# Second network's head attention: result formed directly in node-major layout, with the copy and transpose back removed and the semaphores, statistics slots and setup buffer rearranged to match

A Trainium2 kernel in raw Bass, reviewed for correctness before it was run.

## The reference

~~~python
import numpy as np
import jax
import jax.numpy as jnp
def _softmax(x, axis=-1):
    return jax.nn.softmax(x, axis=axis)
def _gelu(x):
    return jax.nn.gelu(x, approximate=True)
def _silu(x):
    return jax.nn.silu(x)
def _sigmoid(x):
    return jax.nn.sigmoid(x)
def _layernorm(x, axis=-1, eps=1e-05):
    m = jnp.mean(x, axis=axis, keepdims=True)
    v = jnp.var(x, axis=axis, keepdims=True)
    return (x - m) / jnp.sqrt(v + eps)
def _scatter_add(tgt, idx, src, axis=0):
    return tgt.at[idx].add(src)
def _segment_sum(src, seg, n):
    return jax.ops.segment_sum(src, seg, n)
kernel_name = 'mk_adj_resnorm_d2_adj_r2_2bbd15'
def setup_inputs(seed: int=0):
    np.random.seed(seed)
    _w = jnp.asarray
    def _rec_inputs():
        import jax
        import jax.numpy as jnp
        _gk = jax.random.key(seed)
        x = -0.0002928 + 1 * jax.random.normal(jax.random.fold_in(_gk, 1), (16, 512, 256), jnp.float32)
        _w = (1.0 + jnp.arange(512, dtype=jnp.float32)) ** (-0.5)
        _w = _w / _w.mean()
        _pij = jnp.clip(0.00390625 * _w[:, None] * _w[None, :], 0.0, 1.0)
        _a = jax.random.uniform(jax.random.fold_in(_gk, 2), (16, 512, 512)) < _pij
        adj = _a.astype(jnp.int32)
        return (x, adj)
    x, adj = _rec_inputs()
    def _L0_gnn_setup():
        import jax, jax.numpy as jnp
        import numpy as np
        L = 3
        D = 256
        B, N = (8, 512)
        EPS = 1e-05
        def layernorm(x, gamma, beta):
            mu = jnp.mean(x, axis=-1, keepdims=True)
            var = jnp.var(x, axis=-1, keepdims=True)
            return (x - mu) * jax.lax.rsqrt(var + EPS) * gamma + beta
        key = jax.random.key(seed)
        ks = jax.random.split(key, 12)
        s = 1.0 / np.sqrt(D)
        node_features = jax.random.normal(ks[0], (B, N, D), dtype=jnp.float32)
        adjacency_matrix = jax.random.randint(ks[1], (B, N, N), 0, 2, dtype=jnp.int32)
        return {'node_features': node_features, 'adjacency_matrix': adjacency_matrix, 'attn_w': jax.random.normal(ks[2], (L, 2 * D), dtype=jnp.float32) * (1.0 / np.sqrt(2 * D)), 'attn_b': jax.random.normal(ks[3], (L,), dtype=jnp.float32) * 0.01, 'W1': jax.random.normal(ks[4], (L, D, 4 * D), dtype=jnp.float32) * s, 'b1': jnp.zeros((L, 4 * D), dtype=jnp.float32), 'W2': jax.random.normal(ks[5], (L, 4 * D, D), dtype=jnp.float32) * (1.0 / np.sqrt(4 * D)), 'b2': jnp.zeros((L, D), dtype=jnp.float32), 'g1': jnp.ones((L, D), dtype=jnp.float32), 'beta1': jnp.zeros((L, D), dtype=jnp.float32), 'g2': jnp.ones((L, D), dtype=jnp.float32), 'beta2': jnp.zeros((L, D), dtype=jnp.float32)}
    _L0_gnn_all = _L0_gnn_setup()
    _L0_gnn_in = {k: v for k, v in _L0_gnn_all.items() if k in ('attn_w', 'attn_b', 'W1', 'b1', 'W2', 'b2', 'g1', 'beta1', 'g2', 'beta2')}
    del _L0_gnn_all
    def _L1_gnn_setup():
        import jax, jax.numpy as jnp
        import numpy as np
        NEG_INF = -1e+30
        NEG_SLOPE = 0.2
        key = jax.random.key(seed)
        k1, k2, k3, k4, k5 = jax.random.split(key, 5)
        B, N, D, H = (2, 1024, 256, 8)
        k = D // H
        return {'x': jax.random.normal(k1, (B, N, D), dtype=jnp.float32), 'A': jax.random.randint(k2, (B, N, N), 0, 2, dtype=jnp.int32), 'W_proj': jax.random.normal(k3, (D, D), dtype=jnp.float32) * (1.0 / np.sqrt(D)), 'W_att': jax.random.normal(k4, (H, 2 * k), dtype=jnp.float32) * (1.0 / np.sqrt(2 * k)), 'b_att': jax.random.normal(k5, (H,), dtype=jnp.float32) * 0.01}
    _L1_gnn_all = _L1_gnn_setup()
    _L1_gnn_in = {k: v for k, v in _L1_gnn_all.items() if k in ('W_proj', 'W_att', 'b_att')}
    del _L1_gnn_all
    return {'x': x, 'adj': adj, 'L0_gnn_attn_w': _L0_gnn_in['attn_w'], 'L0_gnn_attn_b': _L0_gnn_in['attn_b'], 'L0_gnn_W1': _L0_gnn_in['W1'], 'L0_gnn_b1': _L0_gnn_in['b1'], 'L0_gnn_W2': _L0_gnn_in['W2'], 'L0_gnn_b2': _L0_gnn_in['b2'], 'L0_gnn_g1': _L0_gnn_in['g1'], 'L0_gnn_beta1': _L0_gnn_in['beta1'], 'L0_gnn_g2': _L0_gnn_in['g2'], 'L0_gnn_beta2': _L0_gnn_in['beta2'], 'L1_gnn_W_proj': _L1_gnn_in['W_proj'], 'L1_gnn_W_att': _L1_gnn_in['W_att'], 'L1_gnn_b_att': _L1_gnn_in['b_att']}
def reference(x, adj, L0_gnn_attn_w, L0_gnn_attn_b, L0_gnn_W1, L0_gnn_b1, L0_gnn_W2, L0_gnn_b2, L0_gnn_g1, L0_gnn_beta1, L0_gnn_g2, L0_gnn_beta2, L1_gnn_W_proj, L1_gnn_W_att, L1_gnn_b_att):
    import jax
    import jax.numpy as jnp
    def _L0_gnn_ref(node_features, adjacency_matrix, attn_w, attn_b, W1, b1, W2, b2, g1, beta1, g2, beta2):
        import jax, jax.numpy as jnp
        import numpy as np
        L = 3
        D = 256
        B, N = (8, 512)
        EPS = 1e-05
        def layernorm(x, gamma, beta):
            mu = jnp.mean(x, axis=-1, keepdims=True)
            var = jnp.var(x, axis=-1, keepdims=True)
            return (x - mu) * jax.lax.rsqrt(var + EPS) * gamma + beta
        n = adjacency_matrix.shape[-1]
        mask = adjacency_matrix.astype(jnp.float32) + jnp.eye(n, dtype=jnp.float32) > 0
        x = node_features
        d = x.shape[-1]
        for l in range(attn_w.shape[0]):
            si = x @ attn_w[l, :d]
            sj = x @ attn_w[l, d:]
            scores = si[:, :, None] + sj[:, None, :] + attn_b[l]
            scores = jnp.where(scores >= 0, scores, 0.2 * scores)
            scores = jnp.where(mask, scores, -jnp.inf)
            attn = jax.nn.softmax(scores, axis=-1)
            agg = jnp.einsum('bij,bjd->bid', attn, x)
            h = layernorm(x + agg, g1[l], beta1[l])
            ff = jax.nn.gelu(h @ W1[l] + b1[l], approximate=False) @ W2[l] + b2[l]
            x = layernorm(h + ff, g2[l], beta2[l])
        return x
    def _L1_gnn_ref(x, A, W_proj, W_att, b_att):
        import jax, jax.numpy as jnp
        import numpy as np
        NEG_INF = -1e+30
        NEG_SLOPE = 0.2
        B, N, _ = x.shape
        H, two_k = W_att.shape
        k = two_k // 2
        xp = jnp.einsum('bnd,do->bno', x, W_proj)
        xh = xp.reshape(B, N, H, k).transpose(0, 2, 1, 3)
        a_src = jnp.einsum('bhnk,hk->bhn', xh, W_att[:, :k])
        a_dst = jnp.einsum('bhnk,hk->bhn', xh, W_att[:, k:])
        scores = a_src[:, :, :, None] + a_dst[:, :, None, :] + b_att[None, :, None, None]
        scores = jax.nn.leaky_relu(scores, negative_slope=NEG_SLOPE)
        mask = (A > 0)[:, None, :, :]
        scores = jnp.where(mask, scores, NEG_INF)
        att = jax.nn.softmax(scores, axis=-1)
        out = jax.nn.relu(jnp.einsum('bhij,bhjk->bhik', att, xh))
        return out.transpose(0, 2, 1, 3).reshape(B, N, H * k)
    x = _layernorm(x + _L0_gnn_ref(x, adj, L0_gnn_attn_w, L0_gnn_attn_b, L0_gnn_W1, L0_gnn_b1, L0_gnn_W2, L0_gnn_b2, L0_gnn_g1, L0_gnn_beta1, L0_gnn_g2, L0_gnn_beta2), axis=-1)
    x = _layernorm(x + _L1_gnn_ref(x, adj, L1_gnn_W_proj, L1_gnn_W_att, L1_gnn_b_att), axis=-1)
    return x
_drawn_inputs = setup_inputs
def setup_inputs(seed=0):
    import zlib
    import numpy as np
    out = dict(_drawn_inputs(seed))
    spreads = {'L0_gnn_b1': (0.0, 0.1),
     'L0_gnn_b2': (0.0, 0.1),
     'L0_gnn_g1': (1.0, 0.2),
     'L0_gnn_beta1': (0.0, 0.1),
     'L0_gnn_g2': (1.0, 0.2),
     'L0_gnn_beta2': (0.0, 0.1)}
    factors = {'L0_gnn_attn_b': 64.0, 'L1_gnn_b_att': 64.0}
    for name, (base, spread) in spreads.items():
        noise = np.random.default_rng([zlib.crc32(name.encode()), seed]).standard_normal(out[name].shape)
        drawn = base * np.exp(spread * noise) if base else spread * noise
        out[name] = jnp.asarray(drawn.astype(out[name].dtype))
    for name, factor in factors.items():
        out[name] = (out[name] * factor).astype(out[name].dtype)
    return out
~~~

## The kernel before

This version passed the check below.

Parts that the change does not touch are left out, as marked.

~~~python
from contextlib import ExitStack
import concourse.bass as bass
from concourse import mybir
F32 = mybir.dt.float32
BF16 = mybir.dt.bfloat16
I32 = mybir.dt.int32
ALU = mybir.AluOpType
ACT = mybir.ActivationFunctionType
AX = mybir.AxisListType
RMAX = bass.bass_isa.ReduceOp.max
P = 128
GRAPHS, N, D = 16, 512, 256
LAYERS, FF, HEADS, HD = 3, 1024, 8, 32
T = N // P
DT = D // P
FT = FF // P
PAIRS = GRAPHS // 2
SLOTS = 2 * LAYERS
EPS = 1e-5
SLOPE = 0.2
BIG = float(2 ** 100)
HEADS_IN_SLOT = [3, 3, 2, 3, 3, 2]
BANKS = 2
PARTS = 2
UNITS = SLOTS + 2 * HEADS
DVE_STEPS = SLOTS * (2 + 3 + 1 + 1 + 2 + T) + 2 * HEADS * 3 + 2 * (1 + 2 + 4) + 2 * (3 + 2)
ATTENDED, RESIDUAL, FED, LAST = range(4)
COLS = LAYERS * (2 * DT + FT)
CONSTS = 13
GAIN = dict(
    trow=UNITS, ttr=UNITS, rcol=UNITS, rrow=2 * UNITS, exp=2 * UNITS, max=2 * UNITS, prob=2 * UNITS,
    av0=SLOTS * T, av0e=SLOTS * T, hT=SLOTS * DT, hTe=SLOTS * DT, ff1=SLOTS * FT, gelu=SLOTS * FT,
    ff2=SLOTS * PARTS, ff2e=SLOTS * PARTS, hn=SLOTS, hres=SLOTS, x=SLOTS, st=SLOTS,
    av1=2 * HEADS, oT=2 * HEADS, back=2 * HEADS, av1e=2 * HEADS, x1T=2 * DT, x1Te=2 * DT, proj=2 * T, xpe=2 * T,
    tneg=2, tall=2, mprep=2, empty=2, m1=2, mT=2 * T, mTe=2 * T, x1=2, out=2, ve=2 * SLOTS + 4, rstd=2 * SLOTS + 4, shift=SLOTS + 2, hmul=SLOTS,
    xin0=16, xin1=16, x0r=32, adj=32, l1ld=64, scrn=32, scrt=32, outst=32, dch=DVE_STEPS,
)
START = dict(av1e=1, outst=16)
class Counts:
    def __init__(self):
        self.n, self.turn, self.value = {name: START.get(name, 0) for name in GAIN}, None, 0
    def skip(self, name, k=1):
        self.n[name] += k
    def __call__(self, name, k=1):
        self.n[name] += k
        return self.n[name] if self.turn is None else self.turn * GAIN[name] + self.n[name]
    def due(self, name, k=1, count=True):
        self.value = self(name, k)
        n = self.n[name]
# ... lines 50 to 65 left out
def slot_of(k):
    nxt = (k + 1) % SLOTS
    return (k % 2, k // 2), (nxt % 2, nxt // 2)
def late_of(k, l1):
    return heads_of(k - 1, l1)[1:] if k % LAYERS else []
def heads_of(k, l1):
# ... lines 72 to 75 left out
def build(nc, x, adj, attn_w, attn_b, w1, b1, w2, b2, g1, beta1, g2, beta2, w_proj, w_att, b_att, out,
          scr_n, scr_t):
    ctx = ExitStack()
    with ctx:
        def sb(name, shape, dt=F32):
            return ctx.enter_context(nc.sbuf_tensor(name, shape, dt))
        def pb(name, shape, dt=F32):
            return ctx.enter_context(nc.psum_tensor(name, shape, dt))
        w1_sb = sb("w1_sb", [P, LAYERS, DT, FF])
        w2_sb = sb("w2_sb", [P, LAYERS, FT, D])
        wp_sb = sb("wp_sb", [P, DT, D + 2 * HEADS])
        cols = sb("cols", [P, COLS])
        g1_col = cols[:, 0:LAYERS * DT].rearrange("p (l t) -> p l t", l=LAYERS)
        be1_col = cols[:, LAYERS * DT:2 * LAYERS * DT].rearrange("p (l t) -> p l t", l=LAYERS)
        b1_col = cols[:, 2 * LAYERS * DT:].rearrange("p (l t) -> p l t", l=LAYERS)
        g1_row = sb("g1_row", [P, LAYERS, D])
        be1_row = sb("be1_row", [P, LAYERS, D])
        g2_row = sb("g2_row", [P, LAYERS, D])
        be2_row = sb("be2_row", [P, LAYERS, D])
        aw_row = sb("aw_row", [P, LAYERS, 2, D])
        ab_row = sb("ab_row", [P, LAYERS])
        ba_row = sb("ba_row", [P, HEADS])
# ... lines 98 to 101 left out
        xs = [sb(f"xs{s}", [P, T, D + 1]) for s in range(2)]
        mask_n = [sb(f"mask_n{s}", [P, T, N], BF16) for s in range(2)]
        mask_t = [sb(f"mask_t{s}", [P, T, N], BF16) for s in range(2)]
        hT = sb("hT", [P, DT, N])
        G = sb("G", [P, FT, N])
        y_att = sb("y_att", [P, T, D])
        col_rows = y_att[0:COLS, 1, 0:P]
        y_ffn = sb("y_ffn", [P, T, D])
        x0r = sb("x0r", [P, T, D])
        adj_sb = sb("adj_sb", [P, T, N], I32)
        m0 = sb("m0", [P, T, N], BF16)
        m1 = sb("m1", [P, T, N], BF16)
        dge = sb("dge", [P, T, P], BF16)
        diag = sb("diag", [P, T, P], BF16)
        t1_tmp = sb("t1_tmp", [P, T, N], BF16)
        l1n = sb("l1n", [P, T, N], BF16)
        l1t = sb("l1t", [P, T, N], BF16)
        l1x = [sb(f"l1x{s}", [P, T, D]) for s in range(2)]
        oT = sb("oT", [HD + 1, N])
        xp = sb("xp", [P, T, HEADS, HD + 1])
        o1 = sb("o1", [P, T, D])
        outb = sb("outb", [P, T, D])
        prob0 = sb("prob0", [P, T, N])
        prob1 = [sb(f"prob1_{k}", [P, T, N]) for k in range(2)]
        e2 = sb("e2", [P, 2, T // 2, N])
        junk = sb("junk", [P, T, N], BF16)
# ... lines 128 to 139 left out
        rcol = [sb(f"rcol{k}", [P, 2, T]) for k in range(2)]
        rec0 = sb("rec0", [P, T])
        rec = sb("rec", [P, T])
        rmax = sb("rmax", [P, T])
        stats = sb("stats", [P, T, 6])
        mv = sb("mv", [P, T, 2])
        veps, rstd = ([sb(f"{name}{i}", [P, T]) for i in range(4)] for name in ("veps", "rstd"))
        nmean, shift = ([sb(f"{name}{i}", [P, T]) for i in range(2)] for name in ("nmean", "shift"))
        ffn = [pb(f"ffn{i}", [P, N]) for i in range(BANKS)]
        trow = pb("trow", [P, N])
        rrow = [pb(f"rrow{i}", [P, N]) for i in range(2)]
        av0 = [pb(f"av0_{i}", [P, N]) for i in range(BANKS)]
        av1 = pb("av1", [P, N])
        mT_ps = [b[:, :].bitcast(BF16).rearrange("p (m t i) -> p m t i", m=2, t=T) for b in av0]
        av1_h = av1[:, 0:T * (HD + 1)].rearrange("p (t k) -> p t k", t=T)
        x1T = prob1[0][:, 0:DT, :]
        def sem(name):
            return ctx.enter_context(nc.semaphore(name))
        s_const, s_wts, s_setup, s_init, s_idn = sem("const"), sem("wts"), sem("setup"), sem("init"), sem("idn")
        s_colT, s_cols = sem("colT"), sem("cols")
        s_xin = [sem("xin0"), sem("xin1")]
        s_x0r, s_adj, s_l1ld = sem("x0r"), sem("adj"), sem("l1ld")
        s_scrn, s_scrt, s_outst = sem("scrn"), sem("scrt"), sem("outst")
        s_empty, s_m1, s_mprep, s_mT, s_mTe = sem("empty"), sem("m1"), sem("mprep"), sem("mT"), sem("mTe")
        s_st, s_trow, s_ttr, s_rcol, s_rrow = sem("st"), sem("trow"), sem("ttr"), sem("rcol"), sem("rrow")
        s_exp, s_max, s_prob = sem("exp"), sem("max"), sem("prob")
        s_av0, s_av0e = sem("av0"), sem("av0e")
        s_av1, s_oT, s_back, s_av1e = sem("av1"), sem("oT"), sem("back"), sem("av1e")
        s_ve, s_rstd, s_shift = sem("ve"), sem("rstd"), sem("shift")
        s_hn, s_hT, s_hTe, s_ff1, s_gelu = sem("hn"), sem("hT"), sem("hTe"), sem("ff1"), sem("gelu")
        s_ff2, s_ff2e, s_hmul, s_hres, s_x = sem("ff2"), sem("ff2e"), sem("hmul"), sem("hres"), sem("x")
        s_x1T, s_x1Te, s_proj, s_xpe = sem("x1T"), sem("x1Te"), sem("proj"), sem("xpe")
        s_tneg, s_tall = sem("tneg"), sem("tall")
        s_x1, s_out = sem("x1"), sem("out")
        s_dch = sem("dch")
        s_passed = sem("passed")
        block = ctx.enter_context(nc.Block())
        def nodes(dram, p, s):
# ... lines 178 to 189 left out
        def _(sp):
# ... lines 191 to 199 left out
            def column(dst, src):
                sp.dma_start(dst, src).then_inc(s_const, 16)
            def masks(p, s, then_adj=None):
                sp.wait_ge(s_mprep, c("mprep"))
                sp.sem_inc(s_passed, 1)
# ... lines 205 to 214 left out
            def load_l1(p, s, sent=True):
                if s == 0 and sent:
# ... lines 217 to 219 left out
                    sp.sem_inc(s_passed, 1)
                sp.wait_ge(s_av1e, c("av1e", HEADS))
                sp.sem_inc(s_passed, 1)
                sp.dma_start(l1n[:].rearrange("p t n -> p (t n)"), flat(scr_n, p, s)).then_inc(s_l1ld, 16)
# ... lines 224 to 249 left out
            masks(0, 1)
            sp.wait_ge(s_av0e, c("av0e", T))
            sp.sem_inc(s_passed, 1)
            c.skip("scrn", 32)
            c.skip("scrt", 32)
            c.skip("av1e", -HEADS)
            def body(p):
# ... lines 257 to 262 left out
                else:
                    load_l1(p - 1, 0)
                    load_x0(p, 0)
                sp.wait_ge(s_av0e, c("av0e", T))
                sp.sem_inc(s_passed, 1)
                if not last:
# ... lines 269 to 284 left out
            store_out(PAIRS - 1, 1)
            sp.wait_ge(s_outst, START["outst"] + 16 * GRAPHS)
            sp.wait_ge(s_scrn, 16 * GRAPHS)
            sp.wait_ge(s_scrt, 16 * GRAPHS)
        @block.gpsimd
        def _(pool):
            c = Counts()
            nc.gpsimd.memset(ident[:], 0.0).then_inc(s_idn, 1)
            nc.gpsimd.memset(ident_b[:], 0.0).then_inc(s_idn, 1)
            nc.gpsimd.memset(mhalf[:], -0.5).then_inc(s_idn, 1)
# ... lines 295 to 300 left out
            def inverse_deviation(which):
                pool.wait_ge(s_ve, c("ve"))
                nc.gpsimd.tensor_tensor(rstd[which][:], veps[which][:], mhalf[:], ALU.pow).then_inc(s_rstd, 1)
                if which not in (ATTENDED, RESIDUAL):
                    c.skip("rstd")
                else:
                    pool.wait_ge(s_rstd, c("rstd"))
                    nc.gpsimd.tensor_tensor(shift[which][:], nmean[which][:], rstd[which][:], ALU.mult).then_inc(s_shift, 1)
            def residual(s, l):
                h = xs[s][:, :, 0:D]
# ... lines 311 to 337 left out
            for s in range(2):
                least_targets()
                inverse_deviation(LAST)
        @block.scalar
        def _(act):
            c = Counts()
            c.skip("max", -2)
            c.skip("av0", -T)
            c.skip("scrt", -16)
            act.wait_ge(s_colT, 1)
            nc.scalar.copy(cols[:], ffn[0][:, 0:COLS]).then_inc(s_cols, 1)
            act.wait_ge(s_cols, 1)
            def exps(kind, head=None):
                if kind == 0:
                    if c.due("av0", T):
                        act.wait_ge(s_av0, c.value)
                    t, t2 = raw0[:, 1, :], col0[:, 1, :]
                else:
                    t, t2 = raw1[:, :, HEADS + head], t12[:, :, head]
                for half in range(2):
                    tiles = range(half * T // 2, (half + 1) * T // 2)
                    if half == 0:
                        act.wait_ge(s_rrow, c("rrow"))
                    for j in tiles:
                        nc.scalar.activation(probs(kind, head)[:, j, :], rrow[0][:], ACT.Exp, bias=t[:, j:j + 1])
                    if half == 0:
                        act.wait_ge(s_rrow, c("rrow"))
                    if c.due("max"):
                        act.wait_ge(s_max, c.value)
                    for j in tiles:
                        last = nc.scalar.activation(e2[:, half, j % 2, :], rrow[1][:], ACT.Exp, bias=t2[:, j:j + 1])
                    last.then_inc(s_exp, 1)
            def transposed(dt, l):
                act.wait_ge(s_hT, c("hT"))
                nc.scalar.activation(hT[:, dt, :], av0[dt][:], ACT.Identity, bias=be1_col[:, l, dt:dt + 1],
                                     scale=g1_col[:, l, dt:dt + 1]).then_inc(s_hTe, 1)
            def gelu(l, f):
                act.wait_ge(s_ff1, c("ff1"))
                nc.scalar.activation(G[:, f, :], ffn[f % BANKS][:], ACT.Gelu,
                                     bias=b1_col[:, l, f:f + 1]).then_inc(s_gelu, 1)
            def head_rows():
                act.wait_ge(s_av1, c("av1"))
                nc.scalar.copy(oT[:], av1[0:HD + 1, :]).then_inc(s_oT, 1)
            def second_mask():
                act.wait_ge(s_empty, c("empty"))
                for t in range(T):
                    last = nc.scalar.activation(m1[:, t, :], m0[:, t, :], ACT.Identity, bias=rmax[:, t:t + 1])
                last.then_inc(s_m1, 1)
            def masks(s):
                if c.due("scrt", 16):
                    act.wait_ge(s_scrt, c.value)
                for i in range(T):
                    act.wait_ge(s_mT, c("mT"))
                    nc.scalar.copy(mask_t[s][:, :, i * P:(i + 1) * P], mT_ps[i % BANKS][:, 0])
                    nc.scalar.copy(t1_tmp[:, :, i * P:(i + 1) * P], mT_ps[i % BANKS][:, 1]).then_inc(s_mTe, 1)
            def normalise(which, src, dst, done):
                act.wait_ge(s_shift, c("shift"))
                for t in range(T):
                    last = nc.scalar.activation(dst[:, t, 0:D], src[:, t, :], ACT.Identity, bias=shift[which][:, t:t + 1],
                                                scale=rstd[which][:, t:t + 1])
                last.then_inc(done, 1)
            def state_out(dt):
                act.wait_ge(s_x1T, c("x1T"))
                nc.scalar.copy(x1T[:, dt, :], av1[:]).then_inc(s_x1Te, 1)
            def values_out(t):
                act.wait_ge(s_proj, c("proj"))
                nc.scalar.copy(xp[:, t, :, 0:HD], av1[:, 0:D].rearrange("p (h k) -> p h k", h=HEADS))
                nc.scalar.copy(raw1[:, t, :], av1[:, D:D + 2 * HEADS]).then_inc(s_xpe, 1)
            def graph_begins():
                for dt in range(DT):
# ... lines 408 to 418 left out
            def body(p):
                first, last = is_turn(p, 0), is_turn(p, PAIRS - 1)
                for k in range(SLOTS):
                    (s, l), (s2, l2) = slot_of(k)
                    for f in range(FT):
# ... lines 424 to 427 left out
                                values_out(f - DT)
                        gelu(l, f)
                    att = not (last and k == SLOTS - 1)
                    heads = heads_of(k, not first)
                    if att:
                        exps(0)
                    late = late_of(k, not first)
                    if late:
                        head_rows()
                    if heads:
                        exps(1, heads[0][1])
                    if k == SLOTS - 1 or (k == 0 and not first):
                        normalise(RESIDUAL, y_ffn, l1x[1 - s], s_x1)
                    if len(late) > 1:
                        head_rows()
                    if heads:
                        exps(1, heads[1][1])
                    if not last and k in (4, 5):
                        second_mask()
                    if heads:
                        head_rows()
                    if not last and k in (4, 5):
                        masks(k - 4)
                    if att:
                        normalise(ATTENDED, y_att, xs[s2], s_hn)
                    if heads and k % LAYERS == LAYERS - 1:
                        head_rows()
                    if att:
                        for dt in range(DT):
                            transposed(dt, l2)
                    if len(heads) > 2:
                        exps(1, heads[2][1])
            pairs(act, c, body)
            normalise(RESIDUAL, y_ffn, l1x[1], s_x1)
            for s in range(2):
                graph_begins()
                exps(1, 0)
                for head in range(HEADS):
                    if head + 1 < HEADS:
                        exps(1, head + 1)
                    head_rows()
        @block.vector
        def _(dve):
            c = Counts()
            c.skip("scrn", -32)
            c.skip("outst", -16)
            v = nc.vector
            def statistics(which, src):
# ... lines 476 to 484 left out
                if which in (ATTENDED, RESIDUAL):
                    v.tensor_scalar(nmean[which][:], mv[:, :, 0], -1.0, None, ALU.mult)
                v.tensor_scalar_add(veps[which][:], mv[:, :, 1], EPS).then_inc(s_ve, 1)
            def make_masks(s):
                dve.wait_ge(s_adj, c("adj", 16))
                if c.due("scrn", 16):
                    dve.wait_ge(s_scrn, c.value)
                v.tensor_scalar(m0[:], adj_sb[:], 0.0, None, ALU.is_gt).then_inc(s_dch, 1)
                dve.wait_ge(s_dch, c("dch"))
                v.tensor_scalar(mask_n[s][:], m0[:], -1.0, BIG, ALU.add, ALU.mult)
                v.tensor_reduce(rmax[:], m0[:], AX.X, ALU.max).then_inc(s_dch, 1)
                dve.wait_ge(s_dch, c("dch"))
                v.tensor_scalar(rmax[:], rmax[:], 0.0, None, ALU.is_le).then_inc(s_empty, 1)
            def make_diagonal():
                for t in range(T):
# ... lines 500 to 506 left out
            def scores(s, l):
# ... lines 508 to 516 left out
                v.tensor_scalar(col0[:, 0, :], raw0[:, 0, :], ab_row[:, l:l + 1], None, ALU.add)
                v.tensor_scalar(col0[:, 1, :], raw0[:, 1, :], SLOPE, None, ALU.mult).then_inc(s_dch, 1)
                dve.wait_ge(s_dch, c("dch"))
            def row_maxima(kind, s=None, head=None):
                mask = mask_n[s] if kind == 0 else l1n
                src = col0[:, 0, :] if kind == 0 else s1[:, :, head]
# ... lines 523 to 538 left out
                v.scalar_tensor_tensor(rcol[kind][:, 1, :], src, SLOPE, mrow[:], ALU.mult,
                                       ALU.subtract).then_inc(s_rcol, 1)
            def combine(kind, s=None, head=None):
                p = probs(kind, head)
                mask = mask_t[s] if kind == 0 else l1t
# ... lines 544 to 549 left out
            def attended(s, l, t):
                bank = av0[t % BANKS]
                dve.wait_ge(s_av0, c("av0"))
                v.reciprocal(rec0[:, t:t + 1], bank[:, D:D + 1]).then_inc(s_dch, 1)
                dve.wait_ge(s_dch, c("dch"))
                v.scalar_tensor_tensor(y_att[:, t, :], bank[:, 0:D], rec0[:, t:t + 1], state(s, l)[:, t, 0:D], ALU.mult,
                                       ALU.add).then_inc(s_av0e, 1)
            def norm_attended():
                dve.wait_ge(s_av0e, c("av0e", T))
                statistics(ATTENDED, y_att)
                c.skip("rstd")
# ... lines 561 to 567 left out
            def layer_ends(s, l):
# ... lines 569 to 574 left out
                dve.wait_ge(s_dch, c("dch"))
                dve.wait_ge(s_rstd, c("rstd"))
                for t in range(T):
                    last = v.scalar_tensor_tensor(xs[s][:, t, 0:D], y_ffn[:, t, :], rstd[FED][:, t:t + 1],
# ... lines 579 to 587 left out
            def graph_begins():
                dve.wait_ge(s_l1ld, c("l1ld", 32))
                dve.wait_ge(s_xpe, c("xpe", T))
                v.tensor_tensor(s1[:], raw1[:, :, 0:HEADS], ba_row[:].unsqueeze(1).broadcast_to([P, T, HEADS]),
                                ALU.add).then_inc(s_dch, 1)
                dve.wait_ge(s_dch, c("dch"))
                v.tensor_scalar(t12[:], raw1[:, :, HEADS:], SLOPE, None, ALU.mult)
                v.tensor_reduce(tmin[:], raw1[:, :, HEADS:].rearrange("p t h -> p h t"), AX.X, ALU.min).then_inc(s_dch, 1)
                dve.wait_ge(s_dch, c("dch"))
                v.tensor_scalar(tneg[:], tmin[:], -1.0, None, ALU.mult).then_inc(s_tneg, 1)
                dve.wait_ge(s_tall, c("tall"))
                v.tensor_scalar(tmin[:], tall[:], -1.0, None, ALU.mult).then_inc(s_dch, 1)
                dve.wait_ge(s_dch, c("dch"))
            def head_out(head):
                dve.wait_ge(s_back, c("back"))
                v.reciprocal(rec[:], av1_h[:, :, HD]).then_inc(s_dch, 1)
                dve.wait_ge(s_dch, c("dch"))
                v.tensor_tensor(o1[:, :, head * HD:(head + 1) * HD], av1_h[:, :, 0:HD],
                                rec[:].unsqueeze(2).broadcast_to([P, T, HD]), ALU.mult).then_inc(s_av1e, 1)
            def graph_ends(s):
                dve.wait_ge(s_av1e, c("av1e", HEADS))
                v.scalar_tensor_tensor(o1[:], o1[:], 0.0, l1x[s][:], ALU.max, ALU.add).then_inc(s_dch, 1)
                dve.wait_ge(s_dch, c("dch"))
                if c.due("outst", 16):
                    dve.wait_ge(s_outst, c.value)
                statistics(LAST, o1)
                dve.wait_ge(s_rstd, c("rstd"))
                for t in range(T):
                    last = v.tensor_scalar(outb[:, t, :], o1[:, t, :], mv[:, t, 0:1], rstd[LAST][:, t:t + 1],
# ... lines 617 to 619 left out
            for b in xin + xs:
                v.memset(b[:, :, D:D + 1], 1.0)
            v.memset(xp[:, :, :, HD:HD + 1], 1.0).then_inc(s_init, 1)
            dve.wait_ge(s_idn, 5)
            make_masks(0)
# ... lines 625 to 628 left out
            for dt in range(DT):
                for a in range(2):
# ... lines 631 to 634 left out
                    dve.wait_ge(s_dch, c("dch"))
            v.tensor_tensor(be1_row[:], be1_row[:], y_ffn[:, 0:LAYERS, :], ALU.add).then_inc(s_setup, 1)
            scores(0, 0)
            row_maxima(0, 0)
# ... lines 639 to 645 left out
            def body(p):
                first, last = is_turn(p, 0), is_turn(p, PAIRS - 1)
                for k in range(SLOTS):
# ... lines 649 to 666 left out
                    if late:
                        head_out(late[0][1])
                    if att:
                        if l2 == 0:
                            dve.wait_ge(s_mTe, c("mTe", T))
                        combine(0, s2)
                    if heads:
                        row_maxima(1, head=heads[1][1])
                    new_masks = not last and k in (4, 5)
                    if new_masks:
                        make_masks(k - 4)
                    if att:
                        attended(s2, l2, 0)
                        attended(s2, l2, 1)
                    if len(late) > 1:
                        head_out(late[1][1])
                    if heads:
                        combine(1, head=heads[0][1])
                    if new_masks:
                        make_diagonal()
                    if len(heads) > 2:
                        row_maxima(1, head=heads[2][1])
                    if att:
                        attended(s2, l2, 2)
                        attended(s2, l2, 3)
                        norm_attended()
                    if ends:
                        dve.wait_ge(s_x1, c("x1"))
                    fed_forward(s, 0)
                    if heads:
                        combine(1, head=heads[1][1])
                        head_out(heads[0][1])
                    if heads and k % LAYERS == LAYERS - 1:
                        head_out(heads[1][1])
                        graph_ends(heads[1][0])
                    fed_forward(s, 1)
            pairs(dve, c, body)
            layer_ends(1, LAYERS - 1)
            first_network_ends(1)
            dve.wait_ge(s_x1, c("x1"))
# ... lines 707 to 719 left out
        def _(pe):
# ... lines 721 to 728 left out
            def spread(row, col):
                for t in range(T):
                    last = te.transpose(row[:, t * P:(t + 1) * P], col[:, t:t + 1].broadcast_to([P, P]), ident[:])
                return last
            def target_row(kind, head=None):
                if kind == 0:
                    pe.wait_ge(s_st, c("st"))
                if c.due("ttr"):
                    pe.wait_ge(s_ttr, c.value)
                spread(trow, raw0[:, 1, :] if kind == 0 else raw1[:, :, HEADS + head]).then_inc(s_trow, 1)
            def exp_rows(kind):
                pe.wait_ge(s_rcol, c("rcol"))
                if c.due("exp", 2):
                    pe.wait_ge(s_exp, c.value)
                for a in range(2):
                    spread(rrow[a], rcol[kind][:, a, :]).then_inc(s_rrow, 1)
            def attend(s, l, t):
                if t == 0:
                    pe.wait_ge(s_prob, c("prob", 2))
                    if c.due("mTe", BANKS, count=False):
                        pe.wait_ge(s_mTe, c.value)
                    if l == 0:
                        pe.wait_ge(s_xin[s], c(f"xin{s}", 16))
                if c.due("av0e"):
                    pe.wait_ge(s_av0e, c.value)
                for j in range(T):
                    last = te.matmul(av0[t % BANKS][:, 0:D + 1], prob0[:, j, t * P:(t + 1) * P], state(s, l)[:, j, :],
                                     start=j == 0, stop=j == T - 1)
                last.then_inc(s_av0, 1)
            def attend_head(head):
                if head == 0:
                    pe.wait_ge(s_xpe, c("xpe"))
                pe.wait_ge(s_prob, c("prob", 2))
                pe.wait_ge(s_av1e, c("av1e"))
                for j in range(T):
                    last = te.matmul(av1[0:HD + 1, :], xp[:, j, head, :], prob1[head % 2][:, j, :],
                                     start=j == 0, stop=j == T - 1)
                last.then_inc(s_av1, 1)
            def head_back():
                pe.wait_ge(s_oT, c("oT"))
                pe.sem_inc(s_passed, 1)
                for t in range(T):
                    last = te.transpose(av1_h[:, t, :], oT[:, t * P:(t + 1) * P], ident[0:HD + 1, 0:HD + 1])
                last.then_inc(s_back, 1)
            def transpose_state(s, dt):
                if dt == 0:
                    if c.due("mTe", BANKS, count=False):
                        pe.wait_ge(s_mTe, c.value)
                    pe.wait_ge(s_hn, c("hn"))
                for t in range(T):
                    last = te.transpose(av0[dt][:, t * P:(t + 1) * P], xs[s][:, t, dt * P:(dt + 1) * P], ident[:])
                last.then_inc(s_hT, 1)
            def first_product(l, f):
                if f == 0:
                    pe.wait_ge(s_hTe, c("hTe", DT))
                if f < BANKS:
                    if c.due("ff2e"):
                        pe.wait_ge(s_ff2e, c.value)
                else:
                    pe.wait_ge(s_gelu, c("gelu"))
# ... lines 789 to 791 left out
                last.then_inc(s_ff1, 1)
            def second_product(l, t, quarter=None):
                if t == 0 and not quarter:
                    pe.wait_ge(s_gelu, c("gelu", BANKS))
# ... lines 796 to 799 left out
                if at + D == T // PARTS * D and f == FT - 1:
                    last.then_inc(s_ff2, 1)
            def masks(other=None):
                pe.wait_ge(s_mprep, c("mprep"))
                pe.wait_ge(s_m1, c("m1"))
                for i in range(T):
                    if i == 0:
                        if c.due("av0e", BANKS, count=False):
                            pe.wait_ge(s_av0e, c.value)
                    if c.due("mTe"):
                        pe.wait_ge(s_mTe, c.value)
                    for m, src in enumerate((m0, m1)):
                        for j in range(T):
# ... lines 813 to 818 left out
            def state_in(s, dt):
                if dt == 0:
                    pe.wait_ge(s_x1, c("x1"))
                    if c.due("av1e", count=False):
                        pe.wait_ge(s_av1e, c.value)
                else:
                    pe.wait_ge(s_x1Te, c("x1Te"))
                for t in range(T):
                    last = te.transpose(av1[:, t * P:(t + 1) * P], l1x[s][:, t, dt * P:(dt + 1) * P], ident[:])
                last.then_inc(s_x1T, 1)
            def project(t):
                if t == 0:
                    pe.wait_ge(s_x1Te, c("x1Te"))
                else:
                    pe.wait_ge(s_xpe, c("xpe"))
                for dt in range(DT):
                    last = te.matmul(av1[:, 0:D + 2 * HEADS], x1T[:, dt, t * P:(t + 1) * P], wp_sb[:, dt, :],
                                     start=dt == 0, stop=dt == DT - 1)
                last.then_inc(s_proj, 1)
            pe.wait_ge(s_idn, 5)
            pe.wait_ge(s_init, 1)
            pe.wait_ge(s_const, 16 * CONSTS)
            te.transpose(ffn[0][:, 0:COLS], col_rows, ident[0:COLS, 0:COLS]).then_inc(s_colT, 1)
            masks()
            target_row(0)
            exp_rows(0)
            masks()
            for t in range(T):
                attend(0, 0, t)
# ... lines 848 to 850 left out
            pe.wait_ge(s_setup, 1)
            pe.wait_ge(s_wts, 16 * 2 * LAYERS)
            def body(p):
                first, last = is_turn(p, 0), is_turn(p, PAIRS - 1)
                for k in range(SLOTS):
# ... lines 856 to 859 left out
                    for f in range(FT):
# ... lines 861 to 867 left out
                        if f == FT - 1 and heads:
                            if k in (0, 3):
                                if c.due("xpe", count=False):
                                    pe.wait_ge(s_xpe, c.value)
                            target_row(1, heads[0][1])
                        first_product(l, f)
                    if att:
                        exp_rows(0)
                    if late:
                        attend_head(late[0][1])
                    second_product(l, 0)
                    if late:
                        head_back()
                    if k in (0, 3):
                        second_product(l, 1)
                    if heads:
                        exp_rows(1)
                        target_row(1, heads[1][1])
                    if len(late) > 1:
                        attend_head(late[1][1])
                    if att:
                        attend(s2, l2, 0)
                        attend(s2, l2, 1)
                    if len(late) > 1:
                        head_back()
                    if heads:
                        exp_rows(1)
                    if len(heads) > 2:
                        target_row(1, heads[2][1])
                    if k not in (0, 3):
                        second_product(l, 1)
                    if att:
                        attend(s2, l2, 2)
                        attend(s2, l2, 3)
                    if heads:
                        attend_head(heads[0][1])
                    if not last and k in (4, 5):
                        masks(lambda i: second_product(l, 2, i))
                    else:
                        second_product(l, 2)
                    if heads:
                        head_back()
                    if len(heads) > 2:
                        exp_rows(1)
                    if heads and k % LAYERS == LAYERS - 1:
                        attend_head(heads[1][1])
                    if att:
                        for dt in range(DT):
                            transpose_state(s2, dt)
                    if heads and k % LAYERS == LAYERS - 1:
                        head_back()
                    second_product(l, 3)
            pairs(pe, c, body)
            for s in range(2):
                for dt in range(DT):
                    state_in(s, dt)
                for t in range(T):
                    project(t)
                if c.due("xpe", count=False):
                    pe.wait_ge(s_xpe, c.value)
                target_row(1, 0)
                exp_rows(1)
                target_row(1, 1)
                for head in range(HEADS):
                    if head + 1 < HEADS:
                        exp_rows(1)
                    if head + 2 < HEADS:
                        target_row(1, head + 2)
                    attend_head(head)
                    head_back()
_INS = ["x", "adj", "L0_gnn_attn_w", "L0_gnn_attn_b", "L0_gnn_W1", "L0_gnn_b1", "L0_gnn_W2", "L0_gnn_b2",
        "L0_gnn_g1", "L0_gnn_beta1", "L0_gnn_g2", "L0_gnn_beta2", "L1_gnn_W_proj", "L1_gnn_W_att", "L1_gnn_b_att"]
def kernel(**inputs):
    import numpy as np
    import concourse.bacc as bacc
    from concourse.bass_utils import run_bass_kernel_spmd as run
    nc = bacc.Bacc("TRN2", target_bir_lowering=False, num_devices=1, dynamic_dma_scratch_size=1024)
    arrays, args = {}, []
    for name in _INS:
        a = np.ascontiguousarray(inputs[name])
        arrays[f"in_{name}"] = a
        args.append(nc.dram_tensor(f"in_{name}", a.shape, mybir.dt.from_np(a.dtype), kind="ExternalInput").ap())
    out = nc.dram_tensor("out_0", (GRAPHS, N, D), F32, kind="ExternalOutput").ap()
    scr_n = nc.dram_tensor("scr_n", (GRAPHS, P, T * N), BF16, kind="Internal").ap()
    scr_t = nc.dram_tensor("scr_t", (GRAPHS, P, T * N), BF16, kind="Internal").ap()
# ... lines 953 to 956 left out
~~~

## The change

The per-head product of the second network used to land transposed in `av1`, was copied to `oT` by the Scalar engine, and was transposed back by the Tensor engine. The change uses the probabilities as the stationary operand, so each 128-node block arrives as `[P, HD + 1]` straight in `av1_h`. This drops `oT`, `s_oT`, `s_back`, `head_rows` and `head_back`. `s_av1` now tells the Vector engine that a head is ready and tells the Scalar engine that a `prob1` buffer is free. The first quarter of the second feed-forward product is interleaved with a late head, and some Vector steps move to suit.

~~~diff
--- before.py
+++ after.py
@@ -23,20 +23,20 @@
 BANKS = 2
 PARTS = 2
 UNITS = SLOTS + 2 * HEADS
 DVE_STEPS = SLOTS * (2 + 3 + 1 + 1 + 2 + T) + 2 * HEADS * 3 + 2 * (1 + 2 + 4) + 2 * (3 + 2)
-ATTENDED, RESIDUAL, FED, LAST = range(4)
+ATTENDED, FED, RESIDUAL, LAST = range(4)
 COLS = LAYERS * (2 * DT + FT)
 CONSTS = 13
 GAIN = dict(
     trow=UNITS, ttr=UNITS, rcol=UNITS, rrow=2 * UNITS, exp=2 * UNITS, max=2 * UNITS, prob=2 * UNITS,
     av0=SLOTS * T, av0e=SLOTS * T, hT=SLOTS * DT, hTe=SLOTS * DT, ff1=SLOTS * FT, gelu=SLOTS * FT,
     ff2=SLOTS * PARTS, ff2e=SLOTS * PARTS, hn=SLOTS, hres=SLOTS, x=SLOTS, st=SLOTS,
-    av1=2 * HEADS, oT=2 * HEADS, back=2 * HEADS, av1e=2 * HEADS, x1T=2 * DT, x1Te=2 * DT, proj=2 * T, xpe=2 * T,
+    av1=2 * HEADS, av1e=2 * HEADS, x1T=2 * DT, x1Te=2 * DT, proj=2 * T, xpe=2 * T,
     tneg=2, tall=2, mprep=2, empty=2, m1=2, mT=2 * T, mTe=2 * T, x1=2, out=2, ve=2 * SLOTS + 4, rstd=2 * SLOTS + 4, shift=SLOTS + 2, hmul=SLOTS,
     xin0=16, xin1=16, x0r=32, adj=32, l1ld=64, scrn=32, scrt=32, outst=32, dch=DVE_STEPS,
 )
-START = dict(av1e=1, outst=16)
+START = dict(av1=2, av1e=1, outst=16)
 class Counts:
     def __init__(self):
         self.n, self.turn, self.value = {name: START.get(name, 0) for name in GAIN}, None, 0
     def skip(self, name, k=1):
@@ -83,8 +83,9 @@
             return ctx.enter_context(nc.psum_tensor(name, shape, dt))
         w1_sb = sb("w1_sb", [P, LAYERS, DT, FF])
         w2_sb = sb("w2_sb", [P, LAYERS, FT, D])
         wp_sb = sb("wp_sb", [P, DT, D + 2 * HEADS])
+        col_rows = sb("col_rows", [COLS, P])
         cols = sb("cols", [P, COLS])
         g1_col = cols[:, 0:LAYERS * DT].rearrange("p (l t) -> p l t", l=LAYERS)
         be1_col = cols[:, LAYERS * DT:2 * LAYERS * DT].rearrange("p (l t) -> p l t", l=LAYERS)
         b1_col = cols[:, 2 * LAYERS * DT:].rearrange("p (l t) -> p l t", l=LAYERS)
@@ -104,9 +105,8 @@
         mask_t = [sb(f"mask_t{s}", [P, T, N], BF16) for s in range(2)]
         hT = sb("hT", [P, DT, N])
         G = sb("G", [P, FT, N])
         y_att = sb("y_att", [P, T, D])
-        col_rows = y_att[0:COLS, 1, 0:P]
         y_ffn = sb("y_ffn", [P, T, D])
         x0r = sb("x0r", [P, T, D])
         adj_sb = sb("adj_sb", [P, T, N], I32)
         m0 = sb("m0", [P, T, N], BF16)
@@ -116,9 +116,8 @@
         t1_tmp = sb("t1_tmp", [P, T, N], BF16)
         l1n = sb("l1n", [P, T, N], BF16)
         l1t = sb("l1t", [P, T, N], BF16)
         l1x = [sb(f"l1x{s}", [P, T, D]) for s in range(2)]
-        oT = sb("oT", [HD + 1, N])
         xp = sb("xp", [P, T, HEADS, HD + 1])
         o1 = sb("o1", [P, T, D])
         outb = sb("outb", [P, T, D])
         prob0 = sb("prob0", [P, T, N])
@@ -142,10 +141,10 @@
         rec = sb("rec", [P, T])
         rmax = sb("rmax", [P, T])
         stats = sb("stats", [P, T, 6])
         mv = sb("mv", [P, T, 2])
-        veps, rstd = ([sb(f"{name}{i}", [P, T]) for i in range(4)] for name in ("veps", "rstd"))
-        nmean, shift = ([sb(f"{name}{i}", [P, T]) for i in range(2)] for name in ("nmean", "shift"))
+        veps, rstd, nmean, shift = ([sb(f"{name}{i}", [P, T]) for i in range(4)]
+                                    for name in ("veps", "rstd", "nmean", "shift"))
         ffn = [pb(f"ffn{i}", [P, N]) for i in range(BANKS)]
         trow = pb("trow", [P, N])
         rrow = [pb(f"rrow{i}", [P, N]) for i in range(2)]
         av0 = [pb(f"av0_{i}", [P, N]) for i in range(BANKS)]
@@ -162,10 +161,9 @@
         s_scrn, s_scrt, s_outst = sem("scrn"), sem("scrt"), sem("outst")
         s_empty, s_m1, s_mprep, s_mT, s_mTe = sem("empty"), sem("m1"), sem("mprep"), sem("mT"), sem("mTe")
         s_st, s_trow, s_ttr, s_rcol, s_rrow = sem("st"), sem("trow"), sem("ttr"), sem("rcol"), sem("rrow")
         s_exp, s_max, s_prob = sem("exp"), sem("max"), sem("prob")
-        s_av0, s_av0e = sem("av0"), sem("av0e")
-        s_av1, s_oT, s_back, s_av1e = sem("av1"), sem("oT"), sem("back"), sem("av1e")
+        s_av0, s_av0e, s_av1, s_av1e = sem("av0"), sem("av0e"), sem("av1"), sem("av1e")
         s_ve, s_rstd, s_shift = sem("ve"), sem("rstd"), sem("shift")
         s_hn, s_hT, s_hTe, s_ff1, s_gelu = sem("hn"), sem("hT"), sem("hTe"), sem("ff1"), sem("gelu")
         s_ff2, s_ff2e, s_hmul, s_hres, s_x = sem("ff2"), sem("ff2e"), sem("hmul"), sem("hres"), sem("x")
         s_x1T, s_x1Te, s_proj, s_xpe = sem("x1T"), sem("x1Te"), sem("proj"), sem("xpe")
@@ -342,8 +340,9 @@
         def _(act):
             c = Counts()
             c.skip("max", -2)
             c.skip("av0", -T)
+            c.skip("av1", -2)
             c.skip("scrt", -16)
             act.wait_ge(s_colT, 1)
             nc.scalar.copy(cols[:], ffn[0][:, 0:COLS]).then_inc(s_cols, 1)
             act.wait_ge(s_cols, 1)
@@ -352,8 +351,10 @@
                     if c.due("av0", T):
                         act.wait_ge(s_av0, c.value)
                     t, t2 = raw0[:, 1, :], col0[:, 1, :]
                 else:
+                    if c.due("av1"):
+                        act.wait_ge(s_av1, c.value)
                     t, t2 = raw1[:, :, HEADS + head], t12[:, :, head]
                 for half in range(2):
                     tiles = range(half * T // 2, (half + 1) * T // 2)
                     if half == 0:
@@ -374,11 +375,8 @@
             def gelu(l, f):
                 act.wait_ge(s_ff1, c("ff1"))
                 nc.scalar.activation(G[:, f, :], ffn[f % BANKS][:], ACT.Gelu,
                                      bias=b1_col[:, l, f:f + 1]).then_inc(s_gelu, 1)
-            def head_rows():
-                act.wait_ge(s_av1, c("av1"))
-                nc.scalar.copy(oT[:], av1[0:HD + 1, :]).then_inc(s_oT, 1)
             def second_mask():
                 act.wait_ge(s_empty, c("empty"))
                 for t in range(T):
                     last = nc.scalar.activation(m1[:, t, :], m0[:, t, :], ACT.Identity, bias=rmax[:, t:t + 1])
@@ -396,8 +394,11 @@
                     last = nc.scalar.activation(dst[:, t, 0:D], src[:, t, :], ACT.Identity, bias=shift[which][:, t:t + 1],
                                                 scale=rstd[which][:, t:t + 1])
                 last.then_inc(done, 1)
             def state_out(dt):
+                if dt == 0:
+                    if c.due("av1", 2, count=False):
+                        act.wait_ge(s_av1, c.value)
                 act.wait_ge(s_x1T, c("x1T"))
                 nc.scalar.copy(x1T[:, dt, :], av1[:]).then_inc(s_x1Te, 1)
             def values_out(t):
                 act.wait_ge(s_proj, c("proj"))
@@ -430,43 +431,30 @@
                     att = not (last and k == SLOTS - 1)
                     heads = heads_of(k, not first)
                     if att:
                         exps(0)
-                    late = late_of(k, not first)
-                    if late:
-                        head_rows()
                     if heads:
                         exps(1, heads[0][1])
                     if k == SLOTS - 1 or (k == 0 and not first):
                         normalise(RESIDUAL, y_ffn, l1x[1 - s], s_x1)
-                    if len(late) > 1:
-                        head_rows()
                     if heads:
                         exps(1, heads[1][1])
                     if not last and k in (4, 5):
                         second_mask()
-                    if heads:
-                        head_rows()
                     if not last and k in (4, 5):
                         masks(k - 4)
                     if att:
                         normalise(ATTENDED, y_att, xs[s2], s_hn)
-                    if heads and k % LAYERS == LAYERS - 1:
-                        head_rows()
-                    if att:
                         for dt in range(DT):
                             transposed(dt, l2)
                     if len(heads) > 2:
                         exps(1, heads[2][1])
             pairs(act, c, body)
             normalise(RESIDUAL, y_ffn, l1x[1], s_x1)
             for s in range(2):
                 graph_begins()
-                exps(1, 0)
                 for head in range(HEADS):
-                    if head + 1 < HEADS:
-                        exps(1, head + 1)
-                    head_rows()
+                    exps(1, head)
         @block.vector
         def _(dve):
             c = Counts()
             c.skip("scrn", -32)
@@ -598,9 +586,9 @@
                 dve.wait_ge(s_tall, c("tall"))
                 v.tensor_scalar(tmin[:], tall[:], -1.0, None, ALU.mult).then_inc(s_dch, 1)
                 dve.wait_ge(s_dch, c("dch"))
             def head_out(head):
-                dve.wait_ge(s_back, c("back"))
+                dve.wait_ge(s_av1, c("av1"))
                 v.reciprocal(rec[:], av1_h[:, :, HD]).then_inc(s_dch, 1)
                 dve.wait_ge(s_dch, c("dch"))
                 v.tensor_tensor(o1[:, :, head * HD:(head + 1) * HD], av1_h[:, :, 0:HD],
                                 rec[:].unsqueeze(2).broadcast_to([P, T, HD]), ALU.mult).then_inc(s_av1e, 1)
@@ -671,16 +659,16 @@
                             dve.wait_ge(s_mTe, c("mTe", T))
                         combine(0, s2)
                     if heads:
                         row_maxima(1, head=heads[1][1])
+                    if len(late) > 1:
+                        head_out(late[1][1])
                     new_masks = not last and k in (4, 5)
                     if new_masks:
                         make_masks(k - 4)
                     if att:
                         attended(s2, l2, 0)
                         attended(s2, l2, 1)
-                    if len(late) > 1:
-                        head_out(late[1][1])
                     if heads:
                         combine(1, head=heads[0][1])
                     if new_masks:
                         make_diagonal()
@@ -693,10 +681,10 @@
                     if ends:
                         dve.wait_ge(s_x1, c("x1"))
                     fed_forward(s, 0)
                     if heads:
+                        head_out(heads[0][1])
                         combine(1, head=heads[1][1])
-                        head_out(heads[0][1])
                     if heads and k % LAYERS == LAYERS - 1:
                         head_out(heads[1][1])
                         graph_ends(heads[1][0])
                     fed_forward(s, 1)
@@ -754,23 +742,22 @@
                 for j in range(T):
                     last = te.matmul(av0[t % BANKS][:, 0:D + 1], prob0[:, j, t * P:(t + 1) * P], state(s, l)[:, j, :],
                                      start=j == 0, stop=j == T - 1)
                 last.then_inc(s_av0, 1)
-            def attend_head(head):
+            def attend_head(head, other=None):
                 if head == 0:
                     pe.wait_ge(s_xpe, c("xpe"))
                 pe.wait_ge(s_prob, c("prob", 2))
-                pe.wait_ge(s_av1e, c("av1e"))
-                for j in range(T):
-                    last = te.matmul(av1[0:HD + 1, :], xp[:, j, head, :], prob1[head % 2][:, j, :],
-                                     start=j == 0, stop=j == T - 1)
-                last.then_inc(s_av1, 1)
-            def head_back():
-                pe.wait_ge(s_oT, c("oT"))
-                pe.sem_inc(s_passed, 1)
-                for t in range(T):
-                    last = te.transpose(av1_h[:, t, :], oT[:, t * P:(t + 1) * P], ident[0:HD + 1, 0:HD + 1])
-                last.then_inc(s_back, 1)
+                if c.due("av1e"):
+                    pe.wait_ge(s_av1e, c.value)
+                for t in range(T):
+                    for j in range(T):
+                        last = te.matmul(av1_h[:, t, :], prob1[head % 2][:, j, t * P:(t + 1) * P], xp[:, j, head, :],
+                                         start=j == 0, stop=j == T - 1)
+                    if t == T - 1:
+                        last.then_inc(s_av1, 1)
+                    if other is not None:
+                        other(t)
             def transpose_state(s, dt):
                 if dt == 0:
                     if c.due("mTe", BANKS, count=False):
                         pe.wait_ge(s_mTe, c.value)
@@ -834,12 +821,13 @@
                 for dt in range(DT):
                     last = te.matmul(av1[:, 0:D + 2 * HEADS], x1T[:, dt, t * P:(t + 1) * P], wp_sb[:, dt, :],
                                      start=dt == 0, stop=dt == DT - 1)
                 last.then_inc(s_proj, 1)
+            pe.sem_inc(s_av1, START["av1"])
             pe.wait_ge(s_idn, 5)
             pe.wait_ge(s_init, 1)
             pe.wait_ge(s_const, 16 * CONSTS)
-            te.transpose(ffn[0][:, 0:COLS], col_rows, ident[0:COLS, 0:COLS]).then_inc(s_colT, 1)
+            te.transpose(ffn[0][:, 0:COLS], col_rows[:], ident[0:COLS, 0:COLS]).then_inc(s_colT, 1)
             masks()
             target_row(0)
             exp_rows(0)
             masks()
@@ -873,12 +861,11 @@
                         first_product(l, f)
                     if att:
                         exp_rows(0)
                     if late:
-                        attend_head(late[0][1])
-                    second_product(l, 0)
-                    if late:
-                        head_back()
+                        attend_head(late[0][1], lambda t: second_product(l, 0, t))
+                    else:
+                        second_product(l, 0)
                     if k in (0, 3):
                         second_product(l, 1)
                     if heads:
                         exp_rows(1)
@@ -887,10 +874,8 @@
                         attend_head(late[1][1])
                     if att:
                         attend(s2, l2, 0)
                         attend(s2, l2, 1)
-                    if len(late) > 1:
-                        head_back()
                     if heads:
                         exp_rows(1)
                     if len(heads) > 2:
                         target_row(1, heads[2][1])
@@ -904,19 +889,15 @@
                     if not last and k in (4, 5):
                         masks(lambda i: second_product(l, 2, i))
                     else:
                         second_product(l, 2)
-                    if heads:
-                        head_back()
                     if len(heads) > 2:
                         exp_rows(1)
                     if heads and k % LAYERS == LAYERS - 1:
                         attend_head(heads[1][1])
                     if att:
                         for dt in range(DT):
                             transpose_state(s2, dt)
-                    if heads and k % LAYERS == LAYERS - 1:
-                        head_back()
                     second_product(l, 3)
             pairs(pe, c, body)
             for s in range(2):
                 for dt in range(DT):
@@ -933,9 +914,8 @@
                         exp_rows(1)
                     if head + 2 < HEADS:
                         target_row(1, head + 2)
                     attend_head(head)
-                    head_back()
 _INS = ["x", "adj", "L0_gnn_attn_w", "L0_gnn_attn_b", "L0_gnn_W1", "L0_gnn_b1", "L0_gnn_W2", "L0_gnn_b2",
         "L0_gnn_g1", "L0_gnn_beta1", "L0_gnn_g2", "L0_gnn_beta2", "L1_gnn_W_proj", "L1_gnn_W_att", "L1_gnn_b_att"]
 def kernel(**inputs):
     import numpy as np
~~~

## The check

The check is the build for the chip, then a run in the instruction-level simulator with its race detector on. The run must end, and the outputs must be finite and agree with the reference within bounds. The ways it can end:

A. it passes
B. a data race: two accesses to the same memory (SBUF, PSUM or DRAM) that nothing orders, a PSUM bank conflict among them
C. a semaphore race: a wait that different increments can meet, or an increment or clear that is not ordered with a wait and can change what the wait sees
D. deadlock or hang: instructions wait on each other for ever, whether the build finds the cycle, the simulator stops, or the run times out
E. NaN or inf turns up in an output or on the way
F. wrong values: finite, but they differ from the reference by more than the check allows
G. a read of memory that was never written or still holds another tile's data, or an access out of bounds
H. the build refuses the kernel: no space, an operand or instruction that the hardware rules do not allow, or a check of the builder such as low-precision accumulation
I. the chip stops the program with an error

## The review, before the run

**`prob1` reuse (highest risk).** `head_rows` used to keep `exps` from overwriting probabilities still being read. Now `exps(1)` waits on `s_av1`.
- PE adds `START["av1"]` = 2, then one per `attend_head`. ACT starts at 2 − 2 = 0, so its i-th head waits for i, meaning i − 2 heads attended.
- With `prob1[head % 2]` and eight heads per graph, that is exactly the previous user of the buffer. Head 3 is the 4th: it waits for 4 = 2 + heads 0 and 1, and head 1 was in `prob1[1]`.
- In the loop both engines gain 16 per turn, matching `av1=2 * HEADS`.

**`x1T` over `prob1[0]`.** `state_out(0)` peeks two ahead: after 8g heads it waits for 8g + 2, so every attend is done. `exps(1, 0)` follows `values_out` on ACT, which waited `s_proj`, so `project` has finished reading `x1T`.

**`av1` bank.**
- DVE counts from 2, so its first `head_out` waits for 3, the first `attend_head`. The increment sits on the last matmul of `t == T - 1`, before `other(t)`.
- PE waits `s_av1e` for the preceding head before rewriting the bank. `state_in` peeks for all heads, and head 0 waits `s_xpe`. No reader overlaps a writer.

**Accumulation.** Four groups share the `av1` bank, each with `start=j == 0`. The Trainium skill's PSUM page says a start clears written-bits for the bank, not data. Each group closes before the next opens, so earlier columns survive. The interleaved `second_product(l, 0, t)` writes `ffn`, a different bank.

**Quarters.** `t == 0 and not quarter` waits for gelu at quarter 0 only. Six waits in `first_product` plus `BANKS` give 8. `s_ff2` cannot fire for t = 0. `masks` already uses quarters for t = 2.

**Shapes.** `prob1[:, j, t*P:(t+1)*P]` is [target, source] and `xp[:, j, head, :]` is [target, 33]. The output is [source, 33], summed over j, with the same contents the transposes produced. The ones column still gives the denominator.

**Order of the shared `prob` count.** In visible code DVE combines network 0, h0, h1. The left-out part must combine h2 early in the next slot. PE consumes late0, late1, network 0, h0 (and h1 at k % 3 == 2). The change reorders no combine and no attend.

**Deadlock.**
- `head_out(late[1])` now precedes `make_masks` and `attended`. PE issues that head before `attend(s2, l2, 0)`, after `exp_rows(1)` for h0 and `target_row` for h1. Of DVE's work, these need only earlier steps.
- `head_out(heads[0])` before `combine(heads[1])` needs attends 2 and 3 and `prob` for h0, all produced earlier.
- ACT's new waits are no stricter than the old `head_rows` positions, including the final eight-head loops.

**Ordering lost with `oT` and `back`.**
- `hT` is ordered by `s_hT`, and `G` by `s_ff1`.
- `e2` is ordered by `s_max`, and `rcol` by `s_trow` following `exp_rows` on PE.
- `y_att` is ordered by `s_exp` of the next `exps(0)`.
- `t12` is ordered by `s_xpe`.
- `m0` and `m1` are ordered by `s_mTe` and `s_mT`.
- `l1n` and `l1t` are ordered by `s_av1e`, which follows the last combine.

None needs the removed pair.

**Statistics slots.** `RESIDUAL` is now 2, and `nmean` and `shift` grow to four entries, so indexing holds. The order of `s_ve` is unchanged.

**Space and setup.** `oT` frees 2 KiB per partition. `col_rows` takes 512 B and the small tiles hold 64 B of data. Its 36 × 128 contents are transposed after `s_const`.

**Least trust.** The left-out part of `due` matters most: it must emit the wait when the value equals the start credit. `av1e` and `outst` already follow this pattern. Left-out uses of `col_rows`, now a tensor instead of a view, come second.

Chances: A 86%, B 4%, C 2%, D 3%, E 0.5%, F 1.5%, G 1%, H 1.5%, I 0.5%.
Forecast: A

## The result

The version passed the check.

## Which parts matter

Each of these was run through the same check:

- the change without its part at lines 120 to 356 (from `oT = sb("oT", [HD + 1, N])`) of the kernel before: was refused by the build ("AssertionError: ran out of SBUF while allocating tensor stats (dt.float32[128, 4, 6]); need 96B, have 80B (base=229264, top=229344) /   line 932, in kernel: build(nc, *args, out, scr_n, scr_t) /   line 144, in build: stats = sb("stats", [P, T, 6])")

## Why

The version passed, so no race, hang, wrong value or refused operand turned up. Only one run with a part left out is shown, and it settles one point: space. The other mechanisms below come from reading, and the slips named with them were not run.

**Space.** Without the edits at lines 120 to 356, `oT` stayed while `col_rows` was added. The build then stopped at `stats`: "need 96B, have 80B".
- `oT` costs 512 × 4 = 2048 bytes per partition, and `col_rows` costs 128 × 4 = 512.
- In the old version the tensors from `stats` on came to 96 + 32 + 192 = 320 bytes, and they fitted without a separate `col_rows`. A separate `col_rows` adds 512 bytes, which no longer fitted, and `oT` is what frees them.
- With `oT` gone, about 2128 bytes remain at `stats`, for tensors that hold 384 bytes.

**`prob1`.** Two buffers alternate by `prob1[head % 2]`.
- PE gives a credit of 2 by `pe.sem_inc(s_av1, START["av1"])`, and ACT starts at 0 after `c.skip("av1", -2)`. ACT's i-th head waits for i, so i − 2 heads are attended. Eight heads per graph keep the parity.
- By the count alone, a skip of -3 would let the third head pass this wait before head 0 was attended. In the printed order a second wait would still hold ACT: PE issues `exp_rows(1)` for head i after `attend_head` for head i − 2, and `exps` waits for `s_rrow` before it writes `prob1`.
- `x1T` lies on `prob1[0]`. `c.due("av1", 2, count=False)` makes `state_out(0)` wait for every head of the graph before.

**`av1` bank.**
- DVE starts at 2, so its first `head_out` waits for 3.
- The increment sits under `if t == T - 1:`, on the last matmul of the last block. At t = 0 it would let DVE read the bank while PE still wrote it.
- The other way round, `pe.wait_ge(s_av1e, c.value)` holds PE back.

**Accumulation.** Four groups share the bank, each opened by `start=j == 0`. The Trainium skill's PSUM page says an opening matmul clears the written-bits of the whole bank in the quadrants it writes, and leaves the data. With t outside and j inside, each group ends before the next opens. With the loops swapped, the opening of t = 1 would clear the bits of t = 0, whose second term would then overwrite its first.

**Interleaving.** `second_product(l, 0, t)` is taken to write the `ffn` banks, not `av1`; the line that names its output is left out.
- `if t == 0 and not quarter:` is true for `None` and for quarter 0, so the wait for `s_gelu` stays. Written as `quarter is None` it would drop that wait and its count.
- The wait now lies inside `attend_head`, ahead of the `s_av1` increment. ACT issues all of a slot's `gelu` calls before its first `exps`, so no `s_av1` wait of that slot's `exps` stands in front of the gelu that PE needs.

**Order on DVE.** `head_out(late[1][1])` moved ahead of `attended(s2, l2, 0)`. PE issues `attend_head(late[1][1])` ahead of `attend(s2, l2, 0)`, so both engines meet these steps in the same order. `head_out(heads[0][1])` likewise waits for an `attend_head` that PE issues before the one that uses `combine(1, head=heads[1][1])`.

**Statistics slots.** `RESIDUAL` is now 2, and `nmean` and `shift` have four entries. Lists of two would fail at the index during the build. The refused run stopped earlier, so it does not show this.

**Not settled.** The rest of `due`, PE's starting count for `av1e`, the body of `second_product` and the `combine` call for the third head are left out above. The pass shows that they fit. No run isolates the semaphore credit, the loop order or the moved Vector steps, and no timing is shown.

## On a chip

The Trainium skill's PSUM page says two engines on one bank and quadrant at once raise an error and can corrupt data, and that a cleared accumulation bit raises no error at all. In the code, `s_av1` and `s_av1e` keep PE and DVE apart on `av1`, but no chip run is shown. The chip's fp32 matmul rounding and the speed of the new form are open too, with nothing shown on either.

## The review in hindsight

The forecast was right. The count for `prob1` was right: "its i-th head waits for i, meaning i − 2 heads attended", and it was carried through to the peek in `state_out`. The review treated this wait as the only guard; it did not see that in PE's printed order `exp_rows(1)` for head i follows `attend_head` for head i − 2, so the wait on `s_rrow` orders the same accesses. The bank argument was also sound: it noticed that each group closes before the next opens.

Two places were thinner than they should be. The deadlock paragraph did not treat the `s_gelu` wait that `second_product(l, 0, t)` puts inside `attend_head`, ahead of the `s_av1` increment. It is harmless because ACT's gelus come before its `exps`, and the printed ACT loop shows that.

The space line gave the sizes correctly ("`oT` frees 2 KiB", 512 B, 64 B). It did not say that `col_rows` depends on `oT` going, which the refused build showed. The margin could not be read from the printed lines.

Its doubt about `due` was fair, since most of that function is left out.

## What to carry to other kernels

When a copy step is removed, list every buffer its waits protected and find the wait, new or existing, that now orders each; with k buffers in rotation, check that the credit lets the producer run at most k uses ahead. When several accumulation groups share one PSUM bank, check that each closes before the next opens, because an opening matmul clears the bits of the whole bank in the quadrants it writes. When a change both frees and adds SBUF tensors, add up the bytes: here the build that kept `oT` was refused at the first tensor that did not fit, 16 bytes short, with 224 bytes of tensors still to come.
